# A change to a kernel

A Trainium2 kernel in raw Bass. Each change is traced through the code before it is run; then its result is given, and at the end why.

## The inputs

The reference program's inputs, by name, type and shape:

~~~text
x: float32 [4, 1024, 1024]
ctx_2048: float32 [4, 1024, 1024]
L0_attn_w_qkv: float32 [3072, 1024]
L0_attn_w_proj: float32 [1024, 1024]
L0_attn_b_proj: float32 [1024]
L0_xattn_w: float32 [1024]
L0_xattn_u: float32 [1024]
L0_ffn_w_r: float32 [1024]
L0_ffn_b_r: float32 []
L0_ffn_w1: float32 [1024, 4096]
L0_ffn_b1: float32 [4096]
L0_ffn_w2: float32 [4096, 1024]
L0_ffn_b2: float32 [1024]
~~~

## The kernel

This version passes the check below. Parts that the changes do not touch are left out, as marked.

~~~python
from contextlib import ExitStack
import concourse.bass as bass
from concourse import mybir
F32 = mybir.dt.float32
F32R = mybir.dt.float32r
I32 = mybir.dt.int32
ACT = mybir.ActivationFunctionType
ALU = mybir.AluOpType
ds = bass.ds
P = 128
B, T, C = 4, 1024, 1024
KT = C // P
TT = T // P
HALF = 512
HEAD = 32
DF = 4 * C
# ... lines 17 to 30 left out
    def sem(self, name):
        return self.ctx.enter_context(self.nc.semaphore(f"{self.tag}_{name}"))
def hold(engine, sem, value, spare):
    engine.wait_ge(sem, value)
    engine.sem_inc(spare, 1)
def product3(pe, out, w_hi, w_lo, x_hi, x_lo, start, stop):
    pe.matmul(out, w_hi, x_hi, start=start, stop=False)
    pe.matmul(out, w_hi, x_lo, start=False, stop=False)
    return pe.matmul(out, w_lo, x_hi, start=False, stop=stop)
def attention_phase(nc, x, w_kvq, w_p, b_p, consts_mask, ident_in, x1_dram, kT_dram):
    with ExitStack() as ctx:
        m = Tools(nc, ctx, "att")
        x_tok = m.sb("x_tok", [P, 2, C])
        xn = m.sb("xn", [P, 2, C])
        act_hi = m.sb("act_hi", [P, KT, T], F32R)
        act_lo = m.sb("act_lo", [P, KT, T], F32R)
        w_raw = m.sb("w_raw", [P, 2, 2048])
        w_hi = m.sb("w_hi", [P, 2, 2048], F32R)
        w_lo = m.sb("w_lo", [P, 2, 2048], F32R)
        kvb_hi = m.sb("kvb_hi", [P, KT, 256], F32R)
        kvb_lo = m.sb("kvb_lo", [P, KT, 256], F32R)
        kvb = m.sb("kvb", [P, 256])
        kT = m.sb("kT", [P, 2, KT, P])
        bias = m.sb("bias", [P, C])
        mask = m.sb("mask", [P, P])
        ident = m.sb("ident", [P, P])
# ... lines 57 to 61 left out
        with ExitStack() as kv_only:
            k = Tools(nc, kv_only, "attk")
            kv_hi = k.sb("kv_hi", [P, TT, 258], F32R)
            kv_lo = k.sb("kv_lo", [P, TT, 258], F32R)
        q_hi = m.sb("q_hi", [P, 2, HALF], F32R)
        q_lo = m.sb("q_lo", [P, 2, HALF], F32R)
        rden = m.sb("rden", [P, HALF])
        o = m.sb("o", [P, KT, T])
        pair = [m.ps(f"pair{i}", [P, 2, HALF]) for i in range(4)]
        const_in = m.sem("const_in")
        x_loaded = [m.sem(f"x_loaded{s}") for s in range(2)]
        stat_step, var_ready, rstd_ready = m.sem("stat_step"), m.sem("var_ready"), m.sem("rstd_ready")
        half_set = m.sem("half_set")
        xn_ready, tr_done = m.sem("xn_ready"), m.sem("tr_done")
        xt_hi, xt_lo = m.sem("xt_hi"), m.sem("xt_lo")
        raw_loaded = [m.sem(f"raw_loaded{s}") for s in range(2)]
        w_hi_ready, w_lo_ready = m.sem("w_hi_ready"), m.sem("w_lo_ready")
        kv_main, kv_hi_ready, kv_lo_ready = m.sem("kv_main"), m.sem("kv_hi_ready"), m.sem("kv_lo_ready")
        kv_free, vk_done = m.sem("kv_free"), m.sem("vk_done")
        ones_set = m.sem("ones_set")
        kvb_hi_ready, kvb_lo_ready = m.sem("kvb_hi_ready"), m.sem("kvb_lo_ready")
# ... lines 83 to 88 stand in the diff
        kt_evac = m.sem("kt_evac")
        kt_stored = [m.sem(f"kt_stored{s}") for s in range(2)]
        held = {e: m.sem(f"held_{e}") for e in ("sp", "act", "pool", "pe", "dve")}
        block = ctx.enter_context(nc.Block())
        def w_view(w, s):
            return w[:, s, :].rearrange("p (k n) -> p k n", k=KT)
        def o_view(w, s):
            return w[:, s, 0:KT * P].rearrange("p (k n) -> p k n", k=KT)
        @block.sync
        def _(sp):
            sp.dma_start(mask[:], consts_mask).then_inc(const_in, 16)
            sp.dma_start(ident[:], ident_in).then_inc(const_in, 16)
            sp.dma_start(bias[:], b_p.rearrange("(a n) -> a n", a=1).to_broadcast([P, C])).then_inc(const_in, 16)
            def load_weights(b, idx, s, src, row):
                sp.wait_ge(w_lo_ready, b * 16 + idx + 1)
                sp.dma_start(w_raw[:, s, :], src[ds(row * P, P), :]).then_inc(raw_loaded[s], 16)
# ... lines 105 to 116 stand in the diff
                    load_weights(b, s, s, w_kvq, s)
                with sp.Fori(1, TT // 2) as i:
                    for s in range(2):
                        load_x(b, i * 2 + s, i * 2 + s, s)
                for s in range(2):
                    load_x(b, 8 + s, s, s)
                with sp.Fori(1, 6) as i:
                    for s in range(2):
                        load_weights(b, i * 2 + s, s, w_kvq, i * 2 + s)
                with sp.Fori(0, 2) as i:
# ... lines 127 to 136 stand in the diff
            dve.wait_ge(xn_ready, n + 2)
            hold(dve, stat_step, n * 3 + 2, held["dve"])
            dve.bn_aggr(mv[:], stats[:]).then_inc(stat_step, 1)
            dve.wait_ge(stat_step, n * 3 + 3)
            dve.tensor_scalar(var_eps[:], mv[:, 1:2], LN_EPS, None, ALU.add).then_inc(var_ready, 1)
            dve.wait_ge(rstd_ready, n + 1)
            return dve.tensor_scalar(dst, src, mv[:, 0:1], rstd[:, 0:1], ALU.subtract, ALU.mult)
        @block.vector
        def _(dve):
            dve.sem_inc(xn_ready, 2)
            dve.sem_inc(xt_lo, 2)
            dve.sem_inc(kv_lo_ready, 4)
            dve.sem_inc(kvb_made, 4)
            dve.sem_inc(q_lo_ready, 4)
            dve.sem_inc(o_done, 2)
            dve.sem_inc(x1_ready, 2)
# ... lines 153 to 189 stand in the diff
                    dve.tensor_scalar(rden[:], pair[2 + u % 2][:, 1, :], ATT_EPS, None, ALU.add).then_inc(rden_step, 1)
                    dve.wait_ge(rden_step, (b * 16 + u) * 2 + 1)
                    dve.reciprocal(rden[:], rden[:]).then_inc(rden_step, 1)
                    dve.wait_ge(rden_step, (b * 16 + u) * 2 + 2)
                    dve.tensor_tensor(o[:, u // 2, u % 2 * HALF:u % 2 * HALF + HALF], pair[2 + u % 2][:, 0, :], rden[:],
                                      ALU.mult).then_inc(o_done, 1)
                for u in range(16):
                    dve.wait_ge(q_hi_ready, b * 16 + u + 1)
                    dve.scalar_tensor_tensor(q_lo[:, u % 2, :], pair[u % 4 // 2][:, u % 2, :], 0.0,
                                             q_hi[:, u % 2, :].bitcast(F32), ALU.max, ALU.subtract).then_inc(q_lo_ready, 1)
# ... lines 200 to 220 stand in the diff
            pool.memset(minus_half[:], -0.5).then_inc(half_set, 1)
            pool.wait_ge(half_set, 1)
            pool.wait_ge(const_in, 48)
            def low_weights(b, i, s):
                pool.wait_ge(w_hi_ready, b * 16 + i * 2 + s + 1)
                pool.tensor_tensor(w_lo[:, s, :], w_raw[:, s, :], w_hi[:, s, :].bitcast(F32),
                                   ALU.subtract).then_inc(w_lo_ready, 1)
            def inverse_deviation(n):
                pool.wait_ge(var_ready, n + 1)
                pool.tensor_tensor(rstd[:], var_eps[:], minus_half[:], ALU.pow).then_inc(rstd_ready, 1)
            with pool.Fori(0, B) as b:
                for s in range(2):
                    low_weights(b, 0, s)
                with pool.Fori(0, TT) as t:
                    inverse_deviation(b * 16 + t)
# ... lines 236 to 257 stand in the diff
                act.wait_ge(raw_loaded[s], b * 128 + i * 16 + 16)
                act.activation(w_hi[:, s, :], w_raw[:, s, :], ACT.Copy).then_inc(w_hi_ready, 1)
            with act.Fori(0, B) as b:
# ... lines 261 to 288 stand in the diff
                    act.activation(q_hi[:, u % 2, :], pair[u % 4 // 2][:, u % 2, :], ACT.Relu).then_inc(q_hi_ready, 1)
                    if u in (4, 8):
                        high_weights(b, 5, u // 4 - 1)
                with act.Fori(0, 2) as i:
                    for s in range(2):
# ... lines 294 to 314 stand in the diff
        def _(pe):
            pe.sem_inc(tr_done, 2)
            pe.sem_inc(kv_free, TT - 1)
            pe.sem_inc(nd_done, 2)
            pe.sem_inc(proj_done, 2)
# ... lines 320 to 356 stand in the diff
                    pe.wait_ge(o_done, b * 16 + u + 1)
                    for h in range(2):
                        mm = product3(pe, pair[2 + u % 2][:, h, :], kvb_hi[:, c, h * P:(h + 1) * P], kvb_lo[:, c, h * P:(h + 1) * P],
                                      q_hi[:, u % 2, :], q_lo[:, u % 2, :], True, True)
                    mm.then_inc(nd_done, 1)
                for u in range(16):
                    c, h = u // 2, u % 2
                    s = c // 2 % 2
                    if u % 4 == 0:
                        pe.wait_ge(w_lo_ready, b * 16 + 8 + c // 2 + 1 + 2)
                    pe.wait_ge(q_lo_ready, b * 16 + u + 1)
                    for k in range(KT):
                        mm = product3(pe, pair[u % 4 // 2][:, u % 2, :],
                                      w_view(w_hi, s)[:, k, c % 2 * P:c % 2 * P + P], w_view(w_lo, s)[:, k, c % 2 * P:c % 2 * P + P],
                                      act_hi[:, k, h * HALF:(h + 1) * HALF], act_lo[:, k, h * HALF:(h + 1) * HALF],
                                      k == 0, k == KT - 1)
                    mm.then_inc(q_main, 1)
                    if u == 0:
                        pe.wait_ge(kvb_lo_ready, b * 8 + 8 + 1)
# ... lines 376 to 401 stand in the diff
        k = m.sb("k", [P, 2, T])
        v = m.sb("v", [P, 2, T])
        top = m.sb("top", [P, T + 1])
        p = m.sb("p", [P, T + 1])
        q = m.sb("q", [P, T + 1])
        decay = m.sb("decay", [P, 2, T])
        new = m.sb("new", [P, 2, T])
        own = m.sb("own", [P, 2, T])
# ... lines 410 to 414 left out
        y_tok = m.sb("y_tok", [P, 2, TT, P])
        w_col = m.sb("w_col", [P, KT])
        u_col = m.sb("u_col", [P, KT])
        ident = m.sb("ident", [P, P])
        y_ps = [m.ps(f"y_ps{s}", [P, 2, HALF]) for s in range(2)]
# ... lines 420 to 428 left out
        held = {e: m.sem(f"held_{e}") for e in ("sp", "act", "pool", "pe", "dve")}
# ... lines 430 to 432 left out
        def _(sp):
            sp.dma_start(ident[:], ident_in).then_inc(const_in, 16)
            sp.dma_start(w_col[:], w_in).then_inc(const_in, 16)
            sp.dma_start(u_col[:], u_in).then_inc(const_in, 16)
            with sp.Fori(0, N // 2) as i:
                for s in range(2):
                    sp.wait_ge(y_ready, i * 2 + s + 1)
                    sp.dma_start(k[:, s, :], kT_dram[ds((i * 2 + s) * P, P), :]).then_inc(k_loaded[s], 16)
                    sp.dma_start(v[:, s, :], ctxT[ds((i * 2 + s) * P, P), :]).then_inc(k_loaded[s], 16)
        @block.gpsimd
        def _(pool):
            pool.sem_inc(logs_ready, 1)
            with pool.Fori(0, N // 2) as i:
                for s in range(2):
# ... lines 447 to 449 left out
                    pool.tensor_tensor(decay[:, s, :], top[:, 0:T], top[:, 1:T + 1], ALU.subtract).then_inc(logs_ready, 1)
                    pool.wait_ge(exps_ready, n * 3 + 3 + 1)
                    pool.wait_ge(y_ready, n + 1)
                    pool.tensor_tensor(own_v[:, s, :], own[:, s, :], v[:, s, :], ALU.mult).then_inc(own_v_ready, 1)
        @block.scalar
        def _(act):
            act.sem_inc(exps_ready, 1)
            act.sem_inc(y_evac, 1)
            for s in range(2):
                act.sem_inc(y_stored[s], 16)
            act.wait_ge(const_in, 48)
            with act.Fori(0, B) as b:
                for c in range(KT):
# ... lines 463 to 467 left out
                    act.activation(decay[:, s, :], decay[:, s, :], ACT.Exp, bias=w_col[:, c:c + 1]).then_inc(exps_ready, 1)
# ... lines 469 to 471 left out
                    act.activation(y_tok[:, s, :, :], y_ps[s][:].rearrange("p a (t c) -> p (a t) c", c=P),
                                   ACT.Copy).then_inc(y_evac, 1)
                    act.wait_ge(y_evac, n + 1 + 1)
                    act.dma_start(y_dram[ds(b * T, T), c * P:(c + 1) * P].rearrange("(t p) c -> p t c", p=P),
# ... lines 476 to 479 left out
        def _(dve):
            dve.sem_inc(y_ready, 2)
            dve.sem_inc(own_log, 1)
# ... lines 483 to 487 left out
            with dve.Fori(0, B) as b:
                for c in range(KT):
# ... lines 490 to 494 left out
                    dve.tensor_tensor_scan(top[:, 1:T + 1], w_col[:, c:c + 1].to_broadcast([P, T]), k[:, s, :],
                                           NO_PAST, ALU.add, ALU.max).then_inc(top_ready, 1)
                    dve.wait_ge(top_ready, n + 1)
                    dve.tensor_tensor(new[:, s, :], k[:, s, :], top[:, 1:T + 1], ALU.subtract).then_inc(own_log, 1)
                    dve.tensor_tensor(own[:, s, :], k[:, s, :], top[:, 0:T], ALU.subtract).then_inc(own_log, 1)
                    dve.wait_ge(own_log, n * 4 + 2 + 1)
                    dve.tensor_scalar(own[:, s, :], own[:, s, :], u_col[:, c:c + 1], R_CLAMP, ALU.add, ALU.min).then_inc(own_log, 2)
                    dve.wait_ge(exps_ready, n * 3 + 1 + 1)
                    dve.tensor_tensor(new_v[:], new[:, s, :], v[:, s, :], ALU.mult).then_inc(new_v_ready, 1)
                    dve.wait_ge(exps_ready, n * 3 + 2 + 1)
                    dve.wait_ge(new_v_ready, n + 1)
                    dve.tensor_tensor_scan(q[:, 1:T + 1], decay[:, s, :], new[:, s, :], 0.0, ALU.mult, ALU.add).then_inc(state_ready, 1)
                    dve.tensor_tensor_scan(p[:, 1:T + 1], decay[:, s, :], new_v[:], 0.0, ALU.mult, ALU.add).then_inc(state_ready, 1)
# ... lines 508 to 510 left out
                    dve.tensor_tensor(den[:], own[:, s, :], q[:, 0:T], ALU.add).then_inc(sum_ready, 1)
                    dve.wait_ge(own_v_ready, n + 1)
                    dve.tensor_tensor(num[:], own_v[:, s, :], p[:, 0:T], ALU.add).then_inc(sum_ready, 1)
# ... lines 514 to 520 left out
                    dve.tensor_tensor(y[:, s, :], num[:], den[:], ALU.mult).then_inc(y_ready, 1)
        @block.tensor
        def _(pe):
            pe.sem_inc(y_turned, 1)
            pe.wait_ge(const_in, 48)
            with pe.Fori(0, B) as b:
                for c in range(KT):
# ... lines 528 to 534 left out
                    for t in range(TT):
                        mm = pe.transpose(y_ps[s][:, t // 4, t % 4 * P:t % 4 * P + P], y[:, s, t * P:(t + 1) * P], ident[:])
                    mm.then_inc(y_turned, 1)
def select_phase(nc, x1_dram, y_dram, wr_in, br_in, tri_in, tok_in, score_dram, sel_dram, out):
    with ExitStack() as ctx:
        m = Tools(nc, ctx, "sel")
        x2 = m.sb("x2", [P, TT, C + 1])
        y = m.sb("y", [P, 2, C])
        xn = m.sb("xn", [P, C])
        w_r = m.sb("w_r", [P, C])
        b_r = m.sb("b_r", [P, 1])
        earlier = m.sb("earlier", [P, TT, T])
        tok = m.sb("tok", [P, TT])
        base = m.sb("base", [P, 1])
        tok_f = m.sb("tok_f", [P, TT])
        score = m.sb("score", [P, TT])
        row = m.sb("row", [P, T])
        scrap = m.sb("scrap", [P, T])
        above = m.sb("above", [P, TT])
        tied = m.sb("tied", [P, TT])
        rank = m.sb("rank", [P, TT])
        rank_i = m.sb("rank_i", [P, TT], I32)
# ... lines 557 to 562 left out
        x_loaded = [m.sem(f"x_loaded{s}") for s in range(2)]
# ... lines 564 to 568 left out
        held = {e: m.sem(f"held_{e}") for e in ("sp", "act", "pool", "pe", "dve")}
        block = ctx.enter_context(nc.Block())
        @block.sync
        def _(sp):
            sp.dma_start(w_r[:], wr_in.rearrange("(a n) -> a n", a=1).to_broadcast([P, C])).then_inc(const_in, 16)
# ... lines 574 to 576 left out
            with sp.Fori(0, B) as b:
                sp.wait_ge(rows_left, b + 1)
                hold(sp, x2_stored, b * 128 + 16, held["sp"])
                with sp.Fori(0, TT // 2) as i:
                    for s in range(2):
                        t = i * 2 + s
                        rows = ds(b * T + t * P, P)
                        sp.wait_ge(x2_ready, b * 8 + t + 1)
                        sp.dma_start(x2[:, ds(t, 1), 0:C].rearrange("p a n -> p (a n)"), x1_dram[rows, :]).then_inc(x_loaded[s], 16)
                        sp.dma_start(y[:, s, :], y_dram[rows, :]).then_inc(x_loaded[s], 16)
                sp.wait_ge(score_ready, b + 1)
                sp.dma_start(score_dram[ds(b * T, T)].rearrange("(p t) -> p t", p=P), score[:]).then_inc(score_stored, 16)
                sp.wait_ge(score_stored, b * 16 + 16)
                sp.dma_start(row[:], score_dram[ds(b * T, T)].rearrange("(a n) -> a n", a=1).to_broadcast([P, T])).then_inc(row_loaded, 16)
        @block.scalar
        def _(act):
            act.sem_inc(x2_stored, 16)
            with act.Fori(0, B) as b:
                with act.Fori(0, TT) as t:
                    act.wait_ge(x2_ready, b * 8 + t + 1 + 2)
                    act.dma_start(out[ds(b * T + t * P, P), :], x2[:, ds(t, 1), 0:C].rearrange("p a n -> p (a n)")).then_inc(x2_stored, 16)
            act.wait_ge(x2_stored, B * 128 + 16)
        @block.vector
        def _(dve):
            dve.sem_inc(x2_ready, 2)
            dve.sem_inc(counted, 1)
            dve.wait_ge(const_in, 64)
            dve.memset(base[:], 0.0).then_inc(base_step, 1)
            with dve.Fori(0, B) as b:
                dve.wait_ge(base_step, b * 2 + 1)
                dve.tensor_scalar(tok_f[:], tok[:], base[:, 0:1], None, ALU.add).then_inc(base_step, 1)
                dve.wait_ge(base_step, b * 2 + 2)
                for t in range(TT):
                    s = t % 2
                    first = (b * 8 + t) * 4
                    here = x2[:, t, 0:C]
                    dve.wait_ge(x_loaded[s], b * 128 + t // 2 * 32 + 32)
                    dve.tensor_copy(x2[:, t, C:C + 1].bitcast(I32), tok_f[:, t:t + 1])
                    dve.tensor_tensor(here, here, y[:, s, :], ALU.add).then_inc(x2_ready, 1)
                    dve.wait_ge(x2_ready, b * 8 + t + 1 + 2)
                    for h in range(2):
                        dve.bn_stats(stats[:, h, :], x2[:, t, h * HALF:(h + 1) * HALF]).then_inc(step, 1)
                    hold(dve, step, first + 2, held["dve"])
                    dve.bn_aggr(mv[:], stats[:]).then_inc(step, 1)
                    dve.wait_ge(step, first + 3)
                    dve.tensor_scalar(var_eps[:], mv[:, 1:2], LN_EPS, None, ALU.add).then_inc(var_ready, 1)
                    dve.wait_ge(rstd_ready, b * 8 + t + 1)
                    dve.wait_ge(counted, b * 24 + t + 1)
                    dve.tensor_scalar(xn[:], here, mv[:, 0:1], rstd[:, 0:1], ALU.subtract, ALU.mult).then_inc(step, 1)
                    dve.wait_ge(step, first + 4)
                    dve.tensor_tensor_reduce(scrap[:], xn[:], w_r[:], 1.0, 0.0, ALU.mult, ALU.add,
                                             rank[:, t:t + 1]).then_inc(counted, 1)
                dve.wait_ge(counted, b * 24 + 8 + 1)
                dve.tensor_scalar(score[:], rank[:], b_r[:, 0:1], None, ALU.add).then_inc(score_ready, 1)
                dve.wait_ge(score_ready, b + 1)
                dve.wait_ge(row_loaded, b * 16 + 16)
                for t in range(TT):
                    dve.wait_ge(counted, b * 24 + 8 + t * 2 + 1)
                    dve.tensor_scalar(scrap[:], row[:], score[:, t:t + 1], None, ALU.is_gt, ALU.add,
                                      accum_out=above[:, t:t + 1]).then_inc(counted, 1)
                    dve.wait_ge(counted, b * 24 + 9 + t * 2 + 1)
                    dve.scalar_tensor_tensor(scrap[:], row[:], score[:, t:t + 1], earlier[:, t, :],
                                             ALU.is_equal, ALU.mult, accum_out=tied[:, t:t + 1]).then_inc(counted, 1)
                dve.wait_ge(counted, b * 24 + 24 + 1)
                dve.tensor_tensor(above[:], above[:], tied[:], ALU.add).then_inc(rank_ready, 1)
                dve.wait_ge(rank_ready, b * 2 + 1)
                dve.wait_ge(rows_left, b + 1)
                dve.tensor_scalar(rank_i[:], above[:], base[:, 0:1], None, ALU.add).then_inc(rank_ready, 1)
                dve.wait_ge(rank_ready, b * 2 + 2)
                dve.tensor_scalar(base[:], base[:], float(T), None, ALU.add).then_inc(base_step, 1)
        @block.gpsimd
        def _(pool):
            pool.sem_inc(rows_left, 1)
            pool.memset(minus_half[:], -0.5).then_inc(half_set, 1)
            pool.wait_ge(half_set, 1)
            with pool.Fori(0, B) as b:
                with pool.Fori(0, TT) as t:
                    pool.wait_ge(var_ready, b * 8 + t + 1)
                    pool.tensor_tensor(rstd[:], var_eps[:], minus_half[:], ALU.pow).then_inc(rstd_ready, 1)
                hold(pool, rank_ready, b * 2 + 2, held["pool"])
                for t in range(TT):
                    pool.indirect_dma_start(sel_dram, bass.IndirectOffsetOnAxis(rank_i[:, t:t + 1], 0),
                                            x2[:, t, :], None).then_inc(scattered, 16)
                hold(pool, scattered, b * 128 + 128, rows_left)
def ffn_phase(nc, sel_dram, w1, b1_in, w2, b2_in, ident_in, out):
    ST = SEL // P
    FT = CHUNK // P
    with ExitStack() as ctx:
        m = Tools(nc, ctx, "ffn")
        x2 = m.sb("x2", [P, ST, C + 1])
        xn = m.sb("xn", [P, 2, C])
        xT_hi = m.sb("xT_hi", [P, KT, SEL], F32R)
        xT_lo = m.sb("xT_lo", [P, KT, SEL], F32R)
        w_raw = m.sb("w_raw", [P, 2, 4096])
        w1_hi = m.sb("w1_hi", [P, KT, CHUNK], F32R)
        w1_lo = m.sb("w1_lo", [P, KT, CHUNK], F32R)
        w2_hi = m.sb("w2_hi", [P, FT, C], F32R)
        w2_lo = m.sb("w2_lo", [P, FT, C], F32R)
# ... lines 675 to 677 left out
        acc = m.sb("acc", [P, ST, C])
        b1 = m.sb("b1", [P, DF // P])
        b2 = m.sb("b2", [P, C])
        ident = m.sb("ident", [P, P])
# ... lines 682 to 686 left out
        h_ps = [m.ps(f"h_ps{s}", [P, 2, HALF]) for s in range(2)]
        o_ps = [m.ps(f"o_ps{s}", [P, 2, HALF]) for s in range(2)]
        const_in, x_loaded, step = m.sem("const_in"), m.sem("x_loaded"), m.sem("step")
        xn_ready, tr_done, xt_hi, xt_lo = m.sem("xn_ready"), m.sem("tr_done"), m.sem("xt_hi"), m.sem("xt_lo")
# ... lines 691 to 696 left out
        held = {e: m.sem(f"held_{e}") for e in ("sp", "act", "pool", "pe", "dve")}
        block = ctx.enter_context(nc.Block())
        @block.sync
        def _(sp):
            sp.dma_start(ident[:], ident_in).then_inc(const_in, 16)
            sp.dma_start(b1[:], b1_in).then_inc(const_in, 16)
            sp.dma_start(b2[:], b2_in.rearrange("(a n) -> a n", a=1).to_broadcast([P, C])).then_inc(const_in, 16)
            with sp.Fori(0, B) as b:
                sp.wait_ge(rows_left, b + 1)
                sp.dma_start(x2[:], sel_dram[ds(b * T, SEL), :].rearrange("(t p) c -> p t c", p=P)).then_inc(x_loaded, 16)
                with sp.Fori(0, STEPS) as j:
                    sp.wait_ge(w1_lo_ready, b * STEPS + j + 1)
                    sp.dma_start(w_raw[:, 0, :], w1[ds(j * P, P), :]).then_inc(w1_loaded, 16)
# ... lines 710 to 737 left out
        def _(act):
            act.wait_ge(const_in, 48)
            with act.Fori(0, B) as b:
# ... lines 741 to 744 left out
                with act.Fori(0, STEPS) as j:
# ... lines 746 to 752 left out
                    for f in range(FT):
# ... lines 754 to 758 left out
                        act.activation(h[:, f % 2, :], h_ps[f // 2][:, f % 2, :], ACT.Gelu_apprx_tanh,
                                       bias=b1[:, ds(j * FT + f, 1)]).then_inc(h_ready, 1)
# ... lines 761 to 802 left out
        def _(pe):
# ... lines 804 to 806 left out
            with pe.Fori(0, B) as b:
                for t in range(ST):
# ... lines 809 to 811 left out
                    for k in range(KT):
                        mm = pe.transpose(h_ps[t % 2][:, k // 4, k % 4 * P:k % 4 * P + P], xn[:, t % 2, k * P:(k + 1) * P], ident[:])
                    mm.then_inc(tr_done, 1)
                hold(pe, xt_lo, b * 4 + 4, held["pe"])
                with pe.Fori(0, STEPS) as j:
                    n = b * STEPS + j
                    pe.wait_ge(w1_lo_ready, n + 1 + 1)
                    for f in range(FT):
                        for k in range(KT):
                            mm = product3(pe, h_ps[f // 2][:, f % 2, :], w1_hi[:, k, f * P:(f + 1) * P], w1_lo[:, k, f * P:(f + 1) * P],
# ... lines 822 to 824 left out
                    for t in range(ST):
# ... lines 826 to 829 left out
                        for c in range(2):
                            for f in range(FT):
                                if t == 0 and c == 0:
                                    pe.wait_ge(h_lo_ready, n * FT + f + 1 + 1)
                                mm = product3(pe, o_ps[t % 2][:, c, :], h_hi[:, f, t * P:(t + 1) * P], h_lo[:, f, t * P:(t + 1) * P],
# ... lines 835 to 837 left out
def build(nc, x, ctxT, w_kvq, w_p, b_p, w_decay, u_bonus, w_r, b_r, w1, b1, w2, b2, head_mask, identity, earlier, token, out):
    x1_dram = nc.dram_tensor("x1", [B * T, C], F32).ap()
    kT_dram = nc.dram_tensor("kT", [B * C, T], F32).ap()
# ... lines 841 to 889 left out
~~~

## The check

Each version is built for the chip and then run in the instruction-level simulator with its race detector on. The run must end, and the outputs must be finite and agree with the reference within bounds. A version can fail by a data race, a semaphore race, a deadlock, NaN or inf, wrong values, a read of memory that it has not written, or a refusal by the build. The simulator fills memory that was never written with NaN and refuses most reads of bytes that still belong to an earlier tile. The race detector takes semaphore waits and drains, with what follows from them, as order. Queue order serves between TensorE's matmuls and transposes, except in the row-tile case below; on another engine it does not order a compute instruction's write after an earlier compute instruction's read, whatever the distance. It also counts as data races, when nothing orders them, two engines on one PSUM bank and 32-partition quadrant, reads included; two matmuls from different row tiles of one tiling mode into one bank and quadrant; and two Pool instructions in which different Q7 cores both read or both write the same 16 partitions, the cores being counted from each operand's start partition. A wait on an engine's compute instruction covers its earlier compute instructions. Most reads of SBUF or PSUM bytes last written under another tensor's name are refused, padding included.

## Change 1, to the kernel above

~~~diff
--- before.py
+++ after.py
@@ -83,6 +83,7 @@
         kvb_made = m.sem("kvb_made")
         q_main, q_hi_ready, q_lo_ready = m.sem("q_main"), m.sem("q_hi_ready"), m.sem("q_lo_ready")
         nd_done, o_done, rden_step = m.sem("nd_done"), m.sem("o_done"), m.sem("rden_step")
+        wp_lo_dve = m.sem("wp_lo_dve")
         os_hi_ready, os_lo_ready = m.sem("os_hi_ready"), m.sem("os_lo_ready")
         xb_ready, proj_done, x1_ready = m.sem("xb_ready"), m.sem("proj_done"), m.sem("x1_ready")
         x1_stored = [m.sem(f"x1_stored{s}") for s in range(2)]
@@ -105,12 +106,9 @@
             def load_x(b, n, t, s):
                 sp.wait_ge(xn_ready, b * 16 + n + 1)
                 sp.dma_start(x_tok[:, s, :], x[ds(b * T + t * P, P), :]).then_inc(x_loaded[s], 16)
-            def store_x1(b, i):
-                for s in range(2):
-                    sp.wait_ge(x1_ready, b * 8 + i * 2 + s + 1 + 2)
-                    sp.dma_start(x1_dram[ds(b * T + (i * 2 + s) * P, P), :], x_tok[:, s, :]).then_inc(x1_stored[s], 16)
-                for s in range(2):
-                    hold(sp, x1_stored[s], b * 64 + i * 16 + 16, held["sp"])
+            def store_x1(b, t, s):
+                sp.wait_ge(x1_ready, b * 8 + t + 1 + 2)
+                sp.dma_start(x1_dram[ds(b * T + t * P, P), :], x_tok[:, s, :]).then_inc(x1_stored[s], 16)
             with sp.Fori(0, B) as b:
                 for s in range(2):
                     load_x(b, s, s, s)
@@ -127,10 +125,14 @@
                     for s in range(2):
                         load_weights(b, i * 2 + s + 12, s, w_p, i * 2 + s)
                 with sp.Fori(0, TT // 2 - 1) as i:
-                    store_x1(b, i)
                     for s in range(2):
+                        store_x1(b, i * 2 + s, s)
+                        hold(sp, x1_stored[s], b * 64 + i * 16 + 16, held["sp"])
                         load_x(b, i * 2 + s + 10, i * 2 + s + 2, s)
-                store_x1(b, TT // 2 - 1)
+                for s in range(2):
+                    store_x1(b, TT - 2 + s, s)
+                for s in range(2):
+                    hold(sp, x1_stored[s], b * 64 + 64, held["sp"])
         def layer_norm(dve, src, dst, n):
             for h in range(2):
                 dve.bn_stats(stats[:, h, :], src[:, h * HALF:(h + 1) * HALF]).then_inc(stat_step, 1)
@@ -153,37 +155,52 @@
             dve.sem_inc(kvb_lo_ready, 1)
             dve.wait_ge(const_in, 48)
             with dve.Fori(0, B) as b:
-                with dve.Fori(0, TT // 2) as i:
-                    for s in range(2):
-                        t = i * 2 + s
-                        dve.wait_ge(x_loaded[s], b * 128 + i * 16 + 16)
-                        dve.wait_ge(tr_done, b * 16 + t + 1)
-                        layer_norm(dve, x_tok[:, s, :], xn[:, s, :], b * 16 + t).then_inc(xn_ready, 1)
-                        dve.wait_ge(xt_hi, b * 8 + t + 1)
-                        dve.tensor_tensor(act_lo[:, :, ds(t * P, P)], pair[s][:].rearrange("p a (k t) -> p (a k) t", t=P),
-                                          act_hi[:, :, ds(t * P, P)].bitcast(F32), ALU.subtract).then_inc(xt_lo, 1)
+                def norm(t):
+                    s = t % 2
+                    dve.wait_ge(x_loaded[s], b * 128 + t // 2 * 16 + 16)
+                    dve.wait_ge(tr_done, b * 16 + t + 1)
+                    layer_norm(dve, x_tok[:, s, :], xn[:, s, :], b * 16 + t).then_inc(xn_ready, 1)
+                def low_xt(t):
+                    dve.wait_ge(xt_hi, b * 8 + t + 1)
+                    dve.tensor_tensor(act_lo[:, :, t * P:(t + 1) * P], pair[3][:].rearrange("p a (k t) -> p (a k) t", t=P),
+                                      act_hi[:, :, t * P:(t + 1) * P].bitcast(F32), ALU.subtract).then_inc(xt_lo, 1)
+                def low_kv(g, t):
+                    bank = pair[t % 4 // 2][:, t % 2, :]
+                    dve.wait_ge(kv_hi_ready, (b * 8 + g) * 8 + t + 1)
+                    dve.scalar_tensor_tensor(kv_lo[:, t, 0:P], bank[:, 0:P], 0.0, kv_hi[:, t, 0:P].bitcast(F32),
+                                             ALU.max, ALU.subtract)
+                    dve.tensor_tensor(kv_lo[:, t, P:2 * P], bank[:, P:2 * P], kv_hi[:, t, P:2 * P].bitcast(F32),
+                                      ALU.subtract).then_inc(kv_lo_ready, 1)
+                def head_blocks(g, s):
+                    vk = pair[2][:, s, :]
+                    dve.wait_ge(kvb_lo_ready, b * 8 + g + 1)
+                    dve.wait_ge(vk_done, b * 8 + g + 1 + 1)
+                    dve.tensor_tensor(kvb[:, 0:P], vk[:, 0:P], mask[:], ALU.mult).then_inc(kvb_made, 1)
+                    dve.tensor_scalar(kvb[:, P:2 * P], mask[:], vk[:, P:P + 1], None, ALU.mult).then_inc(kvb_made, 1)
+                    dve.wait_ge(kvb_hi_ready, b * 8 + g + 1)
+                    dve.tensor_tensor(kvb_lo[:, ds(g, 1), :].rearrange("p a n -> p (a n)"),
+                                      kvb[:], kvb_hi[:, ds(g, 1), :].rearrange("p a n -> p (a n)").bitcast(F32),
+                                      ALU.subtract).then_inc(kvb_lo_ready, 1)
+                def group(g, s):
+                    for t in range(TT):
+                        low_kv(g, t)
+                    head_blocks(g, s)
+                norm(0)
                 dve.wait_ge(o_done, b * 16 + 2)
                 dve.memset(kv_hi[:, :, 256:258].bitcast(F32), 1.0).then_inc(ones_set, 1)
                 dve.memset(kv_lo[:, :, 256:258].bitcast(F32), 0.0).then_inc(ones_set, 1)
-                with dve.Fori(0, KT // 2) as i:
-                    for s in range(2):
-                        g = i * 2 + s
-                        for t in range(TT):
-                            bank = pair[t % 4 // 2][:, t % 2, :]
-                            dve.wait_ge(kv_hi_ready, (b * 8 + g) * 8 + t + 1)
-                            dve.scalar_tensor_tensor(kv_lo[:, t, 0:P], bank[:, 0:P], 0.0, kv_hi[:, t, 0:P].bitcast(F32),
-                                                     ALU.max, ALU.subtract)
-                            dve.tensor_tensor(kv_lo[:, t, P:2 * P], bank[:, P:2 * P], kv_hi[:, t, P:2 * P].bitcast(F32),
-                                              ALU.subtract).then_inc(kv_lo_ready, 1)
-                        vk = pair[2][:, s, :]
-                        dve.wait_ge(kvb_lo_ready, b * 8 + g + 1)
-                        dve.wait_ge(vk_done, b * 8 + g + 1 + 1)
-                        dve.tensor_tensor(kvb[:, 0:P], vk[:, 0:P], mask[:], ALU.mult).then_inc(kvb_made, 1)
-                        dve.tensor_scalar(kvb[:, P:2 * P], mask[:], vk[:, P:P + 1], None, ALU.mult).then_inc(kvb_made, 1)
-                        dve.wait_ge(kvb_hi_ready, b * 8 + g + 1)
-                        dve.tensor_tensor(kvb_lo[:, ds(g, 1), :].rearrange("p a n -> p (a n)"),
-                                          kvb[:], kvb_hi[:, ds(g, 1), :].rearrange("p a n -> p (a n)").bitcast(F32),
-                                          ALU.subtract).then_inc(kvb_lo_ready, 1)
+                for t in range(TT):
+                    if t < TT - 1:
+                        norm(t + 1)
+                    low_xt(t)
+                    if t:
+                        low_kv(0, t - 1)
+                low_kv(0, TT - 1)
+                head_blocks(0, 0)
+                with dve.Fori(0, KT // 2 - 1) as i:
+                    group(i * 2 + 1, 1)
+                    group(i * 2 + 2, 0)
+                group(KT - 1, 1)
                 def attend(u):
                     dve.wait_ge(o_done, b * 16 + u + 2)
                     dve.wait_ge(nd_done, b * 16 + u + 1 + 2)
@@ -200,21 +217,28 @@
                     if u:
                         attend(u - 1)
                 attend(15)
-                with dve.Fori(0, TT // 2) as i:
-                    for s in range(2):
-                        t = i * 2 + s
-                        dve.wait_ge(os_hi_ready, b * 8 + t + 1)
-                        dve.tensor_tensor(o_view(w_lo, s), o[:, :, ds(t * P, P)], o_view(w_hi, s).bitcast(F32),
-                                          ALU.subtract).then_inc(os_lo_ready, 1)
-                    for s in range(2):
-                        t = i * 2 + s
-                        dve.wait_ge(proj_done, b * 8 + t + 1 + 2)
-                        dve.wait_ge(xb_ready, b * 8 + t + 1)
-                        dve.tensor_tensor(x_tok[:, s, :], pair[s][:].rearrange("p a n -> p (a n)"), x_tok[:, s, :],
-                                          ALU.add).then_inc(x1_ready, 1)
-                        dve.wait_ge(x1_ready, b * 8 + t + 1 + 2)
-                        dve.wait_ge(tr_done, b * 16 + 8 + t + 1)
-                        layer_norm(dve, x_tok[:, s, :], xn[:, s, :], b * 16 + 8 + t).then_inc(xn_ready, 1)
+                for j in (1, 3):
+                    dve.wait_ge(w_hi_ready, b * 16 + 12 + j + 1)
+                    cols = slice(j * 256, j * 256 + 256)
+                    dve.tensor_tensor(act_lo[:, :, cols], w_view(w_raw, j % 2), act_hi[:, :, cols].bitcast(F32),
+                                      ALU.subtract).then_inc(wp_lo_dve, 1)
+                def low_o(t):
+                    s = t % 2
+                    dve.wait_ge(os_hi_ready, b * 8 + t + 1)
+                    dve.tensor_tensor(o_view(w_lo, s), o[:, :, t * P:(t + 1) * P], o_view(w_hi, s).bitcast(F32),
+                                      ALU.subtract).then_inc(os_lo_ready, 1)
+                low_o(0)
+                for t in range(TT):
+                    s = t % 2
+                    if t < TT - 1:
+                        low_o(t + 1)
+                    dve.wait_ge(proj_done, b * 8 + t + 1 + 2)
+                    dve.wait_ge(xb_ready, b * 8 + t + 1)
+                    dve.tensor_tensor(x_tok[:, s, :], pair[s][:].rearrange("p a n -> p (a n)"), x_tok[:, s, :],
+                                      ALU.add).then_inc(x1_ready, 1)
+                    dve.wait_ge(x1_ready, b * 8 + t + 1 + 2)
+                    dve.wait_ge(tr_done, b * 16 + 8 + t + 1)
+                    layer_norm(dve, x_tok[:, s, :], xn[:, s, :], b * 16 + 8 + t).then_inc(xn_ready, 1)
         @block.gpsimd
         def _(pool):
             pool.sem_inc(w_lo_ready, 2)
@@ -236,22 +260,24 @@
                 with pool.Fori(1, 6) as i:
                     for s in range(2):
                         low_weights(b, i, s)
-                with pool.Fori(0, 2) as i:
-                    for s in range(2):
-                        pool.wait_ge(w_hi_ready, b * 16 + 12 + i * 2 + s + 1)
-                        cols = ds((i * 2 + s) * 256, 256)
-                        pool.tensor_tensor(act_lo[:, :, cols], w_view(w_raw, s), act_hi[:, :, cols].bitcast(F32),
+                for j in range(4):
+                    pool.wait_ge(w_hi_ready, b * 16 + 12 + j + 1)
+                    cols = slice(j * 256, j * 256 + 256)
+                    if j % 2 == 0:
+                        pool.tensor_tensor(act_lo[:, :, cols], w_view(w_raw, j % 2), act_hi[:, :, cols].bitcast(F32),
                                            ALU.subtract).then_inc(w_lo_ready, 1)
-                with pool.Fori(0, TT // 2) as i:
-                    for s in range(2):
-                        t = i * 2 + s
-                        pool.wait_ge(x_loaded[s], b * 128 + 64 + i * 16 + 16)
-                        pool.tensor_tensor(x_tok[:, s, :], x_tok[:, s, :], bias[:], ALU.add).then_inc(xb_ready, 1)
-                    for s in range(2):
-                        inverse_deviation(b * 16 + 8 + i * 2 + s)
+                    else:
+                        pool.wait_ge(w_lo_ready, b * 16 + 12 + j + 2)
+                        pool.wait_ge(wp_lo_dve, b * 2 + j // 2 + 1)
+                        pool.sem_inc(w_lo_ready, 1)
+                for t in range(TT):
+                    s = t % 2
+                    pool.wait_ge(x_loaded[s], b * 128 + 64 + t // 2 * 16 + 16)
+                    pool.tensor_tensor(x_tok[:, s, :], x_tok[:, s, :], bias[:], ALU.add).then_inc(xb_ready, 1)
+                    inverse_deviation(b * 16 + 8 + t)
         @block.scalar
         def _(act):
-            act.sem_inc(kt_evac, 1)
+            act.sem_inc(kt_evac, 2)
             for s in range(2):
                 act.sem_inc(kt_stored[s], 16)
             def high_weights(b, i, s):
@@ -261,28 +287,39 @@
                 act.wait_ge(proj_done, b * 8 + 2)
                 for s in range(2):
                     high_weights(b, 0, s)
-                with act.Fori(0, TT // 2) as i:
-                    for s in range(2):
-                        t = i * 2 + s
-                        act.wait_ge(tr_done, b * 16 + t + 1 + 2)
-                        act.activation(act_hi[:, :, ds(t * P, P)], pair[s][:].rearrange("p a (k t) -> p (a k) t", t=P),
-                                       ACT.Copy).then_inc(xt_hi, 1)
-                with act.Fori(0, KT // 2) as i:
-                    for s in range(2):
-                        g = i * 2 + s
-                        for t in range(TT):
-                            bank = pair[t % 4 // 2][:, t % 2, :]
-                            act.wait_ge(kv_main, (b * 8 + g) * 8 + t + 1)
-                            if t < TT - 1:
-                                act.wait_ge(kv_free, (b * 8 + g) * 7 + t + 1)
-                            else:
-                                act.wait_ge(vk_done, b * 8 + g + 1)
-                            act.activation(kv_hi[:, t, 0:P], bank[:, 0:P], ACT.Relu)
-                            act.activation(kv_hi[:, t, P:2 * P], bank[:, P:2 * P], ACT.Copy).then_inc(kv_hi_ready, 1)
-                        act.wait_ge(kvb_made, (b * 8 + g) * 2 + 2 + 4)
-                        act.activation(kvb_hi[:, ds(g, 1), :].rearrange("p a n -> p (a n)"), kvb[:],
-                                       ACT.Copy).then_inc(kvb_hi_ready, 1)
-                        high_weights(b, i + 1, s)
+                def high_xt(t):
+                    act.wait_ge(tr_done, b * 16 + t + 1 + 2)
+                    act.activation(act_hi[:, :, t * P:(t + 1) * P], pair[3][:].rearrange("p a (k t) -> p (a k) t", t=P),
+                                   ACT.Copy).then_inc(xt_hi, 1)
+                def high_kv(g, t):
+                    bank = pair[t % 4 // 2][:, t % 2, :]
+                    act.wait_ge(kv_main, (b * 8 + g) * 8 + t + 1)
+                    if t < TT - 1:
+                        act.wait_ge(kv_free, (b * 8 + g) * 7 + t + 1)
+                    else:
+                        act.wait_ge(vk_done, b * 8 + g + 1)
+                    act.activation(kv_hi[:, t, 0:P], bank[:, 0:P], ACT.Relu)
+                    act.activation(kv_hi[:, t, P:2 * P], bank[:, P:2 * P], ACT.Copy).then_inc(kv_hi_ready, 1)
+                def head_blocks_high(g):
+                    act.wait_ge(kvb_made, (b * 8 + g) * 2 + 2 + 4)
+                    act.activation(kvb_hi[:, ds(g, 1), :].rearrange("p a n -> p (a n)"), kvb[:],
+                                   ACT.Copy).then_inc(kvb_hi_ready, 1)
+                def group(g, s, i):
+                    for t in range(TT):
+                        high_kv(g, t)
+                    head_blocks_high(g)
+                    high_weights(b, i, s)
+                for t in range(TT):
+                    high_xt(t)
+                    if t:
+                        high_kv(0, t - 1)
+                high_kv(0, TT - 1)
+                head_blocks_high(0)
+                high_weights(b, 1, 0)
+                with act.Fori(0, KT // 2 - 1) as i:
+                    group(i * 2 + 1, 1, i + 1)
+                    group(i * 2 + 2, 0, i + 2)
+                group(KT - 1, 1, KT // 2)
                 for u in range(16):
                     act.wait_ge(q_main, b * 16 + u + 1)
                     act.wait_ge(nd_done, b * 16 + u + 1)
@@ -294,21 +331,28 @@
                         act.wait_ge(raw_loaded[s], b * 128 + 96 + i * 16 + 16)
                         act.activation(act_hi[:, :, ds((i * 2 + s) * 256, 256)], w_view(w_raw, s),
                                        ACT.Copy).then_inc(w_hi_ready, 1)
-                act.wait_ge(o_done, b * 16 + 16 + 2)
-                with act.Fori(0, TT // 2) as i:
-                    for s in range(2):
-                        t = i * 2 + s
-                        act.wait_ge(proj_done, b * 8 + t + 1)
-                        act.activation(o_view(w_hi, s), o[:, :, ds(t * P, P)], ACT.Copy).then_inc(os_hi_ready, 1)
-                    for s in range(2):
-                        t = i * 2 + s
-                        act.wait_ge(tr_done, b * 16 + 8 + t + 1 + 2)
-                        act.wait_ge(kt_stored[s], b * 64 + i * 16 + 16)
-                        act.activation(kT[:, s, :, :], pair[2 + s][:].rearrange("p a (k t) -> p (a k) t", t=P),
-                                       ACT.Copy).then_inc(kt_evac, 1)
-                        act.wait_ge(kt_evac, b * 8 + t + 1 + 1)
-                        act.dma_start(kT_dram[ds(b * C, C), ds(t * P, P)].rearrange("(k c) t -> c k t", c=P),
-                                      kT[:, s, :, :]).then_inc(kt_stored[s], 16)
+                def high_o(t):
+                    s = t % 2
+                    act.wait_ge(o_done, b * 16 + (15 if t < TT // 2 else 16) + 2)
+                    act.wait_ge(proj_done, b * 8 + t + 1)
+                    act.activation(o_view(w_hi, s), o[:, :, t * P:(t + 1) * P], ACT.Copy).then_inc(os_hi_ready, 1)
+                def turned_k(t):
+                    s = t % 2
+                    act.wait_ge(tr_done, b * 16 + 8 + t + 1 + 2)
+                    act.wait_ge(kt_stored[s], b * 64 + t // 2 * 16 + 16)
+                    act.activation(kT[:, s, :, :], pair[2 + s][:].rearrange("p a (k t) -> p (a k) t", t=P),
+                                   ACT.Copy).then_inc(kt_evac, 1)
+                    act.wait_ge(kt_evac, b * 8 + t + 1 + 2)
+                    act.dma_start(kT_dram[ds(b * C, C), t * P:(t + 1) * P].rearrange("(k c) t -> c k t", c=P),
+                                  kT[:, s, :, :]).then_inc(kt_stored[s], 16)
+                high_o(0)
+                high_o(1)
+                for t in range(TT):
+                    if t:
+                        turned_k(t - 1)
+                    if t + 2 < TT:
+                        high_o(t + 2)
+                turned_k(TT - 1)
             for s in range(2):
                 act.wait_ge(kt_stored[s], B * 64 + 16)
         @block.tensor
@@ -320,37 +364,51 @@
             pe.sem_inc(vk_done, 1)
             pe.wait_ge(const_in, 48)
             with pe.Fori(0, B) as b:
-                with pe.Fori(0, TT // 2) as i:
-                    for s in range(2):
-                        t = i * 2 + s
-                        pe.wait_ge(xn_ready, b * 16 + t + 1 + 2)
-                        pe.wait_ge(xt_lo, b * 8 + t + 1)
-                        for k in range(KT):
-                            mm = pe.transpose(pair[s][:, k // 4, k % 4 * P:k % 4 * P + P],
-                                              xn[:, s, k * P:(k + 1) * P], ident[:])
-                        mm.then_inc(tr_done, 1)
-                pe.wait_ge(xt_lo, b * 8 + 8 + 2)
-                hold(pe, ones_set, b * 2 + 2, held["pe"])
-                with pe.Fori(0, KT // 2) as i:
-                    for s in range(2):
-                        g = i * 2 + s
-                        n = (b * 8 + g) * 8
-                        pe.wait_ge(w_lo_ready, b * 16 + g + 1 + 2)
-                        pe.wait_ge(kvb_made, (b * 8 + g) * 2 + 2)
-                        def k_times_v(t):
-                            pe.wait_ge(kv_lo_ready, n + t + 1 + 4)
-                            return product3(pe, pair[2][:, s, 0:130], kv_hi[:, t, 0:P], kv_lo[:, t, 0:P],
-                                            kv_hi[:, t, P:258], kv_lo[:, t, P:258], t == 0, t == TT - 1)
-                        for t in range(TT):
-                            pe.wait_ge(kv_lo_ready, n + t + 1)
-                            for k in range(KT):
-                                mm = product3(pe, pair[t % 4 // 2][:, t % 2, 0:256],
-                                              act_hi[:, k, t * P:(t + 1) * P], act_lo[:, k, t * P:(t + 1) * P],
-                                              w_view(w_hi, s)[:, k, :], w_view(w_lo, s)[:, k, :], k == 0, k == KT - 1)
-                            mm.then_inc(kv_main, 1)
-                            if t:
-                                k_times_v(t - 1).then_inc(kv_free, 1)
-                        k_times_v(TT - 1).then_inc(vk_done, 1)
+                def turn_xn(t):
+                    pe.wait_ge(xn_ready, b * 16 + t + 1 + 2)
+                    pe.wait_ge(xt_lo, b * 8 + t + 2)
+                    for k in range(KT):
+                        mm = pe.transpose(pair[3][:, k // 4, k % 4 * P:k % 4 * P + P],
+                                          xn[:, t % 2, k * P:(k + 1) * P], ident[:])
+                    mm.then_inc(tr_done, 1)
+                def k_and_v(g, s, t):
+                    pe.wait_ge(kv_lo_ready, (b * 8 + g) * 8 + t + 1)
+                    for k in range(KT):
+                        mm = product3(pe, pair[t % 4 // 2][:, t % 2, 0:256],
+                                      act_hi[:, k, t * P:(t + 1) * P], act_lo[:, k, t * P:(t + 1) * P],
+                                      w_view(w_hi, s)[:, k, :], w_view(w_lo, s)[:, k, :], k == 0, k == KT - 1)
+                    mm.then_inc(kv_main, 1)
+                def k_times_v(g, s, t):
+                    pe.wait_ge(kv_lo_ready, (b * 8 + g) * 8 + t + 1 + 4)
+                    mm = product3(pe, pair[2][:, s, 0:130], kv_hi[:, t, 0:P], kv_lo[:, t, 0:P],
+                                  kv_hi[:, t, P:258], kv_lo[:, t, P:258], t == 0, t == TT - 1)
+                    mm.then_inc(vk_done if t == TT - 1 else kv_free, 1)
+                def group_start(g):
+                    pe.wait_ge(w_lo_ready, b * 16 + g + 1 + 2)
+                    pe.wait_ge(kvb_made, (b * 8 + g) * 2 + 2)
+                def group(g, s):
+                    group_start(g)
+                    for t in range(TT):
+                        k_and_v(g, s, t)
+                        if t:
+                            k_times_v(g, s, t - 1)
+                    k_times_v(g, s, TT - 1)
+                pe.wait_ge(kt_evac, b * 8 + 2)
+                turn_xn(0)
+                group_start(0)
+                pe.wait_ge(ones_set, b * 2 + 2)
+                for t in range(TT):
+                    if t < TT - 1:
+                        turn_xn(t + 1)
+                    pe.wait_ge(xt_lo, b * 8 + t + 1 + 2)
+                    k_and_v(0, 0, t)
+                    if t:
+                        k_times_v(0, 0, t - 1)
+                k_times_v(0, 0, TT - 1)
+                with pe.Fori(0, KT // 2 - 1) as i:
+                    group(i * 2 + 1, 1)
+                    group(i * 2 + 2, 0)
+                group(KT - 1, 1)
                 def numerator_denominator(u):
                     c = u // 2
                     pe.wait_ge(q_lo_ready, b * 16 + u + 1 + 4)
@@ -376,26 +434,31 @@
                     if u:
                         numerator_denominator(u - 1)
                 numerator_denominator(15)
-                hold(pe, w_lo_ready, b * 16 + 16 + 2, held["pe"])
-                with pe.Fori(0, TT // 2) as i:
-                    for s in range(2):
-                        t = i * 2 + s
-                        pe.wait_ge(os_lo_ready, b * 8 + t + 1)
-                        pe.wait_ge(x1_ready, b * 8 + t + 1)
-                        for h in range(2):
-                            for k in range(KT):
-                                mm = product3(pe, pair[s][:, h, :], o_view(w_hi, s)[:, k, :], o_view(w_lo, s)[:, k, :],
-                                              act_hi[:, k, h * HALF:(h + 1) * HALF], act_lo[:, k, h * HALF:(h + 1) * HALF],
-                                              k == 0, k == KT - 1)
-                        mm.then_inc(proj_done, 1)
-                    for s in range(2):
-                        t = i * 2 + s
-                        pe.wait_ge(xn_ready, b * 16 + 8 + t + 1 + 2)
-                        pe.wait_ge(kt_evac, b * 8 + i * 2 + 1)
+                def project(t):
+                    s = t % 2
+                    pe.wait_ge(os_lo_ready, b * 8 + t + 1)
+                    pe.wait_ge(x1_ready, b * 8 + t + 1)
+                    for h in range(2):
+                        if t == 0:
+                            pe.wait_ge(w_lo_ready, b * 16 + 14 + h * 2 + 2)
                         for k in range(KT):
-                            mm = pe.transpose(pair[2 + s][:, k // 4, k % 4 * P:k % 4 * P + P],
-                                              xn[:, s, k * P:(k + 1) * P], ident[:])
-                        mm.then_inc(tr_done, 1)
+                            mm = product3(pe, pair[s][:, h, :], o_view(w_hi, s)[:, k, :], o_view(w_lo, s)[:, k, :],
+                                          act_hi[:, k, h * HALF:(h + 1) * HALF], act_lo[:, k, h * HALF:(h + 1) * HALF],
+                                          k == 0, k == KT - 1)
+                    mm.then_inc(proj_done, 1)
+                def turn_k(t):
+                    s = t % 2
+                    pe.wait_ge(xn_ready, b * 16 + 8 + t + 1 + 2)
+                    pe.wait_ge(kt_evac, b * 8 + t + 1)
+                    for k in range(KT):
+                        mm = pe.transpose(pair[2 + s][:, k // 4, k % 4 * P:k % 4 * P + P],
+                                          xn[:, s, k * P:(k + 1) * P], ident[:])
+                    mm.then_inc(tr_done, 1)
+                for t in range(TT):
+                    project(t)
+                    if t:
+                        turn_k(t - 1)
+                turn_k(TT - 1)
 def wkv_phase(nc, kT_dram, ctxT, w_in, u_in, ident_in, y_dram):
     with ExitStack() as ctx:
         m = Tools(nc, ctx, "wkv")
~~~

### Trace

1. The diff in order.
 - Semaphores: a new `wp_lo_dve`.
 - SP: `store_x1` is split per tile, with a hold on `x1_stored[s]` before each load.
 - DVE: the norm, transpose-low and group 0 work are interleaved. `low_xt` reads `pair[3]`, the memsets of kv columns 256:258 move up, and the group loop is peeled to 0, then 1 to 6, then 7. DVE takes w_p pieces j=1,3 into `act_lo`, and `low_o` runs one tile ahead.
 - Pool: pieces j=0,2 only, with `sem_inc(w_lo_ready, 1)` for 1 and 3; bias add and `rstd` run per tile.
 - ACT: the same interleaving. `kt_evac` starts at 2, `high_o` waits for 15 or 16 units, and `turned_k` lags.
 - PE: `turn_xn` into `pair[3]`, peeled groups, `project`/`turn_k` skewed, and the `w_lo_ready` wait split per h.

2. SP stores. Per slot there are 4 stores a batch, 64 counts. At i=0, s=0 the hold needs b*64+16, the store of t=0. `load_x(b, 10, 2, 0)` waits `xn_ready` >= b*16+11; with the initial 2 that is 9 norms, index 8+0 included, the last reader of slot 0. At i=2, s=1: n=15, 14 norms, index 13 = 8+5. The tail stores t=6,7 and holds b*64+64. The next batch's load into slot 0 needs (b+1)*16+1, 15 norms, the last being t=6. These counts fit.

3. Does `pair[3]` lose a transpose? `turn_xn(t)` waits `xt_lo` >= b*8+t+2; with the initial 2 that means t lows done in this batch. t=0 asks for the whole previous batch, t=1 for `low_xt(0)`, t=7 for `low_xt(6)`. DVE reads after `xt_hi`, so ACT has finished as well. Across batches, `pe.wait_ge(kt_evac, b*8+2)` with the initial 2 requires all b*8 evacuations, which frees `pair[2]` and `pair[3]`. One transpose buffer suffices.

4. Does the interleaving deadlock? PE: turn 0, group start (`w_lo_ready` b*16+3, idx 0), turn 1 (needs low_xt 0), kv 0, turn 2 (low_xt 1), kv 1, k_times_v 0. DVE: norm 0, memsets, norm 1, low_xt 0, norm 2, low_xt 1, low_kv 0. ACT: xt 0, xt 1, kv 0, xt 2, kv 1. norm 2 waits `tr_done` b*16+3, one turn. ACT kv 0 needs `kv_main` from kv 0 on PE, which precedes k_times_v 0. PE turn 3 needs low_xt 2, which follows low_kv 0, which needs ACT kv 0 and so PE kv 0: earlier. At t=7 nothing is turned, low_xt 7 precedes low_kv 6, and PE needs `xt_lo` b*8+10. There is no cycle. SP issues x 2 to 7 on norms alone, and idx 2 is wanted only after group 0.

5. kv banks. `k_and_v(g,s,t)` waits n+t+1 with the initial 4, so t-3 lows are done, which covers t-4 in the same bank. In group 0 of a later batch, `pair[0]` was last read by the x1 add on DVE; the wait `xt_lo` b*8+t+1+2 covers low_xt(t), later on DVE. `pair[2][:, s]` is guarded by `kvb_made`, g-1 blocks made. Bank s holds only one accumulation group at once.

6. Are the memsets too early over memory shared with `o` and `q_hi`? At b=1, `o` was read by ACT `high_o(7)` and DVE `low_o(7)`. DVE waited `os_hi_ready` for 7, then `proj_done` for 7, which PE increments after `os_lo_ready` for 7. So even DVE's own write after its read is ordered by a semaphore. The q readers on PE ended before nd_done 16, which DVE waited for in `attend(15)`. PE waits `ones_set` b*2+2 before any k_times_v reads these columns under the kv names.

7. Peeled groups. ACT: g=0 calls high_weights(1,0); i=0 gives (1,1) and (2,0); i=2 gives (3,1) and (4,0); g=7 gives (4,1). That equals the old i+1 sequence. Group g uses slot g%2 and `w_lo_ready` b*16+g+3. Rewriting `w_hi` slot 0 follows `vk_done` of group 0 through `kvb_made`, so its readers are done. kv_free stays at 7 per group.

8. w_p split. Counts in `w_lo_ready`: 2+12, then j=0 gives 15. j=1: Pool waits 15 and `wp_lo_dve` b*2+1, then increments to 16. j=2 gives 17. j=3 waits 17 and b*2+2, then 18. The direct increment cannot overtake the attached one. SP idx 14 waits 15 (piece 0 done) and idx 15 waits 16 (piece 1 done, DVE included). The next batch's idx 1 needs 18. DVE waits `w_hi_ready` b*16+14 and 16; ACT writes those after q_main 16, so PE's reads of the old `act_lo` are over. `project(0)`: h=0 waits b*16+16, pieces 0 and 1, columns 0:512; h=1 waits 18. Every byte has a writer in time.

9. `high_o` early. For t<4 it reads columns 0:512, made by even u up to 14; b*16+15+2 means 15 units, u=0..14. unit 15 writes columns 512:1024, which are disjoint. The q units' readers of `w_hi` are finished, since ACT waited q_main 16.

10. Tail schedule. high_o(2) needs project 0; low_o(2) precedes DVE's x1(1); turn_k 0 follows project 1, which needs low_o(1) and no x1. turned_k(0) precedes high_o(3), which low_o(3) needs at DVE t=2, after norm 8 and norm 9. turn_k(t) waits `kt_evac` b*8+t+1: with the initial 2, t-1 evacuations, so `pair[2+s]` of t-2 is free. norm 8+t needs 8+t-1 turns: t=2 wants turn_k 0. Pool adds bias t, then `rstd` t, in DVE's order. The last trip, t=7, then `turn_k(7)`, closes with turned_k(7).

11. `turned_k` waits `kt_evac` b*8+t+3, its own evacuation, before the DMA, and `kt_stored` b*64+t//2*16+16 before rewriting kT.
 Operands: the DVE piece has two SBUF inputs starting at partition 0 and writes SBUF; Pool touches no PSUM. No tensor is added.
 `act_hi` in the next batch is overwritten by `high_xt(0)` after turn_xn(0), later in PE's in-order stream than project 7; Pool's and DVE's reads of it precede PE's wait for 18.

12. All cross-engine hazards traced have a closing count. The riskiest accesses are DVE's pieces 1 and 3 into `act_lo` from `w_raw`, closed by `pool.wait_ge(wp_lo_dve, b * 2 + j // 2 + 1)` before the increment. A dropped hold before an unseen queue rule is the small remaining doubt. The forecast is a pass.

Verdict before the run: it passes the check (chance of passing: 85 in 100).

### Result

The version passed the check.

## Why change 1 passed

A near version failed with a semaphore race:

~~~text
SemaphoreRace: Pool (I-1305) increments semaphore 114:att_w_lo_ready from 15 to 16 and is not ordered after SP (I-6358)'s wait for it >= 15, which can be met by Pool (I-1296) (incremented it to 15) and also by this update: on hardware the wait may pass after either.
~~~

From that version to this one:

~~~diff
--- before.py
+++ after.py
@@ -268,4 +268,5 @@
                                            ALU.subtract).then_inc(w_lo_ready, 1)
                     else:
+                        pool.wait_ge(w_lo_ready, b * 16 + 12 + j + 2)
                         pool.wait_ge(wp_lo_dve, b * 2 + j // 2 + 1)
                         pool.sem_inc(w_lo_ready, 1)
@@ -393,4 +394,5 @@
                             k_times_v(g, s, t - 1)
                     k_times_v(g, s, TT - 1)
+                pe.wait_ge(kt_evac, b * 8 + 2)
                 turn_xn(0)
                 group_start(0)
~~~

The easiest place to break is Pool's bare `pool.sem_inc(w_lo_ready, 1)` for w_p pieces 1 and 3.

In batch 0 the semaphore starts piece 0 at 14. Pool's subtraction raises it to 15 on completion. SP's load idx 14 waits for at least 15, then overwrites `w_raw` slot 0, which that subtraction reads.

Besides the wait on `w_hi_ready`, which counts ACT's work, the near version had only `pool.wait_ge(wp_lo_dve, b * 2 + j // 2 + 1)` before the bare increment. That line proves DVE finished piece 1 and says nothing of Pool's piece 0. The message names the result: SP's wait for 15 "can be met by Pool (I-1296)" and also by I-1305, the 15-to-16 update. The I-1296 update is likely piece 0's.

`pool.wait_ge(w_lo_ready, b * 16 + 12 + j + 2)` asks for 15 at j=1 and 17 at j=3. The bare increment can then only be the next one.

The rule comes from the message: no other unordered increment may be able to meet a wait. The Trainium skill's PSUM page supplies the mechanism: semaphore operations run on the sequencer, which waits for earlier engine work to be dispatched, not completed. On a chip the near version could thus release SP while Pool still reads `w_raw`; not run.

The trace in hindsight. The forecast was right. Step 8 decided it: j=1 waits for 15 and j=3 for 17, so "The direct increment cannot overtake the attached one." Recounting gives 15, 16, 17 and 18 for the four pieces in batch 0, as stated.

Step 12 credits the guard to the `wp_lo_dve` wait alone. The near version already had that wait and failed, so its summary names only half of the protection; step 8 had both halves.

Step 6 rests on a memory overlap between `o` or `q_hi` and the kv tensors whose placement lines are partly left out. The pass settles step 12's doubt about a dropped hold for the simulator only.

To carry over. When work counted on one semaphore is split between engines and one of them adds a bare `sem_inc` on the other's behalf, check that a wait or an explicit drain first covers its own earlier attached increments on that semaphore, or that it is ordered after the waits that count them, and that it does not wait just for the other engine's work.
